# A change to a kernel

A Trainium2 kernel in raw Bass. Each change is traced through the code before it is run; then its result is given, and at the end why.

## The inputs

From the reference program:

~~~python
kernel_name = 'mk_gnn_resnorm_d4_gnn_r8_e02cb1'
~~~

The reference program's inputs, by name, type and shape:

~~~text
x: float32 [6250, 128]
src: int32 [206250]
dst: int32 [206250]
edge_attr_10: float32 [206250, 10]
edge_attr_32: float32 [206250, 32]
edge_attr_4: float32 [206250, 4]
edge_attr_64: float32 [206250, 64]
edge_weight: float32 [206250]
node_vec1: float32 [6250, 1]
L0_gnn_W: float32 [128, 128]
L0_gnn_a: float32 [256, 1]
L1_gnn_agg_W: float32 [128, 128]
L1_gnn_agg_b: float32 [128]
L1_gnn_W: float32 [256, 128]
L1_gnn_b: float32 [128]
L1_gnn_gamma: float32 [128]
L1_gnn_beta: float32 [128]
L2_gnn_W_fc1: float32 [10, 100]
L2_gnn_W_fc2: float32 [100, 128]
L2_gnn_W_sc0: float32 [32, 32]
L2_gnn_W_sc1: float32 [32, 32]
L2_gnn_W_l1_0: float32 [32, 32]
L2_gnn_W_l1_1: float32 [32, 32]
L2_gnn_W_l2_0: float32 [64, 32]
L2_gnn_W_l2_1: float32 [64, 32]
L2_gnn_W_alpha: float32 [64, 1]
L3_gnn_rad_w0: float32 [64, 256]
L3_gnn_rad_b0: float32 [256]
L3_gnn_rad_w1: float32 [256, 128]
L3_gnn_rad_b1: float32 [128]
L3_gnn_sph_w0: float32 [32, 256]
L3_gnn_sph_b0: float32 [256]
L3_gnn_sph_w1: float32 [256, 128]
L3_gnn_sph_b1: float32 [128]
L3_gnn_wq: float32 [128, 128]
L3_gnn_wk: float32 [128, 128]
L3_gnn_wv: float32 [128, 128]
~~~

## The kernel

This version passes the check below. Parts that the changes do not touch are left out, as marked.

~~~python
from contextlib import ExitStack
import concourse.bass as bass
import numpy as np
from concourse import mybir
f32 = mybir.dt.float32
bf16 = mybir.dt.bfloat16
i32 = mybir.dt.int32
f16 = mybir.dt.float16
ALU = mybir.AluOpType
ACT = mybir.ActivationFunctionType
AX = mybir.AxisListType
P = 128
N = 6250
E = 206250
D = 128
NW = -(-N // P)
NP = NW * P
PAD = NP - 1
T = 4
GE = T * P
S = 4
NI = -(-E // (S * GE))
NG = NI * S
# ... lines 24 to 30 left out
HID = 256
SG = 8
NSG = NT // SG
KW = 16
NK = NP // KW
CW = NP // 8
T0 = 5
VB = 8
UB = 3
# ... lines 40 to 42 left out
U_CONV = UB * (NK // VB)
N_CONV = 61
U_ATT = U_CONV + N_CONV
# ... lines 46 to 49 left out
class Steps:
    def __init__(self, eng, sem, base=0):
        self.eng, self.sem, self.base, self.n = eng, sem, base, 0
    def mark(self, ins):
        self.n += 1
        ins.then_inc(self.sem, 1)
    def wait(self):
        self.eng.wait_ge(self.sem, self.base + self.n)
    def wait_for(self, n):
        self.eng.wait_ge(self.sem, self.base + n)
    def do(self, ins):
        self.mark(ins)
        self.wait()
# ... lines 63 to 106 left out
class EdgeCounts:
    def __init__(self, nc, st):
        def sb(name, shape, dt=f32):
            return st.enter_context(nc.sbuf_tensor(f"count_{name}", shape, dt))
        sem = nc.alloc_semaphore
# ... lines 112 to 118 left out
        self.top = sb("top", [P, VB])
# ... lines 120 to 133 left out
def count_hots(nc, dve, c, at, i, v):
    k, b = VB * i + v, v % 2
    word = dve.value_load(at.words[:, bass.ds(k, 1)], min_val=0, max_val=2 ** 31 - 1)
    first = nc.s_assert_within(dve.snap(word & 2047), 0, NT - T0, skip_runtime_bounds_check_because="windows begin at tiles")
# ... lines 138 to 146 left out
    with dve.If(more > 0):
        with dve.Fori(0, more) as j:
            t = nc.s_assert_within(dve.snap(first + j + T0), 0, NT - 1, skip_runtime_bounds_check_because="windows end at tiles")
            dve.wait_ge(c.free_x, 1)
            dve.sem_inc(c.free_x, -1)
            nc.vector.tensor_scalar(c.rows_x[:], at.lanes[:, v], at.row_key[:, bass.ds(t, 1)], None, ALU.is_equal)
            nc.vector.tensor_scalar(c.cols_x[:], at.cols[:], at.col_key[:, bass.ds(t, 1)], None, ALU.is_equal).then_inc(c.hot_done_x, 1)
def count_measure(nc, dve, c, at, i, v):
# ... lines 155 to 159 left out
    dve.sem_inc(c.turn, 1)
    nc.vector.tensor_tensor_reduce(c.shifted[:], at.s1_rows[:], c.gaps[:, v % 2], 1.0, -3e38, ALU.subtract, ALU.max,
                                   c.top[:, v:v + 1]).then_inc(c.measured, 1)
    if v == VB - 1:
        dve.wait_ge(c.measured, 2 + k + 1)
        nc.vector.tensor_copy(at.best[:, bass.ds(VB * i, VB)], c.top[:]).then_inc(c.best_kept, 1)
def count_sums(nc, pe, c, at, i, v):
    k, b = VB * i + v, v % 2
    def tile(rows, cols, first, last):
        for h in range(2):
            ins = nc.tensor.matmul(c.ps[:, b, h, 0:CW // 2], rows, cols[:, h * (CW // 2):(h + 1) * (CW // 2)], start=first, stop=last)
# ... lines 171 to 177 left out
    with pe.If(more > 0):
        with pe.Fori(0, more):
            pe.wait_ge(c.hot_done_x, 1)
            pe.sem_inc(c.hot_done_x, -1)
            tile(c.rows_x[:], c.cols_x[:], False, False).then_inc(c.free_x, 1)
    tile(c.rows[:, b, T0 - 1], c.cols[:, b, T0 - 1], False, True).then_inc(c.counted, 1)
def count_take(nc, act, c, i, v):
    k, b = VB * i + v, v % 2
# ... lines 186 to 188 left out
    nc.scalar.activation(c.counts[:, v % 4].rearrange("p (h c) -> p h c", h=2), ps, ACT.Copy).then_inc(c.copied, 1)
    act.wait_ge(c.measured, k + 1)
    nc.scalar.activation(c.gaps[:, b].rearrange("p (h c) -> p h c", h=2), ps, ACT.Relu, scale=-1e30, bias=c.big[:]).then_inc(c.gap_done, 1)
def count_edges(nc, at, mlp, c_dram):
    with ExitStack() as st:
        c = EdgeCounts(nc, st)
        mlp.psum(nc, st, "count")
        with nc.Block() as block:
            @block.sync
            def _(sp):
                def body(i, first):
                    u = UB * i
                    for v in range(VB):
                        k = VB * i + v
                        if v == 0 and not first:
                            mlp.store(sp, u - 1)
                        if v in (4, 6):
                            mlp.store(sp, u + v // 2 - 2)
                        if v in (1, 4, 6):
                            mlp.load_next(sp, u + v // 2 - (v > 1))
                        sp.wait_ge(c.copied, k + 1)
                        sp.dma_start(c_dram[bass.ds(k * P, P), :], c.counts[:, v % 4]).then_inc(c.stored[v % 4], 16)
                for s in range(4):
                    sp.sem_inc(c.stored[s], 16)
                body(0, True)
                with sp.Fori(1, NK // VB) as i:
                    body(i, False)
                mlp.store(sp, UB * (NK // VB) - 1)
                for s in range(4):
                    sp.wait_ge(c.stored[s], 16 * (2 * (NK // VB) + 1))
                mlp.stored(sp, UB * (NK // VB) - 1)
            @block.tensor
            def _(pe):
                pe.sem_inc(c.counted, 2)
                with pe.Fori(0, NK // VB) as i:
                    u = UB * i
                    for v in range(VB):
# ... lines 226 to 231 left out
                        if v in COUNT_PAIR1:
                            mlp.tensor_first(nc, pe, u + COUNT_PAIR1[v], range(2, 4))
                        count_sums(nc, pe, c, at, i, v)
            @block.scalar
# ... lines 236 to 248 stand in the diff
                dve.sem_inc(c.measured, 2)
                dve.sem_inc(c.best_kept, 1)
                dve.sem_inc(c.free_x, 1)
                dve.sem_inc(c.lanes_moved, 1)
                def body(i, first):
                    for v in range(VB):
                        count_hots(nc, dve, c, at, i, v)
                        if v == VB - 1:
                            dve.wait_ge(c.hot_done, VB * i + v + 1)
                            dve.wait_ge(c.free_x, 1)
                            nc.vector.tensor_scalar(at.lanes[:], at.lanes[:], float(VB * P), None, ALU.add).then_inc(c.lanes_moved, 1)
                        if v > 1:
# ... lines 261 to 276 stand in the diff
        ps = st.enter_context(nc.psum_tensor("best_ps", [P, 4, P], f32))
        by_node = st.enter_context(nc.sbuf_tensor("best_by_node", [wide, 4, KW], f32))
        best_turned = nc.alloc_semaphore("best_turned")
        best_mine = nc.alloc_semaphore("best_mine")
        best_all = nc.alloc_semaphore("best_all")
        with nc.Block() as block:
# ... lines 283 to 288 left out
            def _(dve):
                own = c.own
                own.mark(nc.vector.memset(top[:], -3e38))
# ... lines 292 to 303 left out
def soft_sums(nc, c_dram, s_nodes, s1_dram, wh, top, acc):
# ... lines 305 to 308 left out
    with ExitStack() as st:
        def sb(name, shape, dt=f32):
            return st.enter_context(nc.sbuf_tensor(f"soft_{name}", shape, dt))
# ... lines 312 to 317 left out
        sem = nc.alloc_semaphore
# ... lines 319 to 329 left out
        with nc.Block() as block:
            @block.sync
            def _(sp):
# ... lines 333 to 336 left out
                for p in range(3):
# ... lines 338 to 340 left out
                    sp.dma_start(s1_row[:, 0:wide], s1_dram[firsts[p] * P:firsts[p] * P + wide].partition_broadcast(P)).then_inc(s1_in[p], 16)
                    with sp.Fori(0, rounds) as i:
# ... lines 343 to 346 left out
            def _(dve):
# ... lines 348 to 358 left out
                def take(p):
                    dve.wait_ge(summed, 2 + NW * (p + 1))
                    full = widths[p] // 3
                    of = ps[:, 0:full, 0:3 * (D + 1)]
                    to = acc[:, firsts[p]:firsts[p] + 3 * full].rearrange("p (b n) f -> p b (n f)", n=3)
                    nc.vector.tensor_copy(to, of).then_inc(taken, 1)
                    rest = widths[p] - 3 * full
                    of = ps[:, full, 0:rest * (D + 1)]
                    to = acc[:, firsts[p] + 3 * full:firsts[p] + widths[p]].rearrange("p n f -> p (n f)")
                    nc.vector.tensor_copy(to, of).then_inc(taken, 1)
                    dve.wait_ge(taken, 2 * (p + 1))
                dve.sem_inc(weighed, 3)
                dve.sem_inc(larger, 2)
# ... lines 372 to 384 left out
            def _(act):
                def both(p, w, n, b):
                    wide = widths[p] * P
                    row = s1_row[:, 0:wide]
# ... lines 389 to 391 left out
                    nc.scalar.activation(exps[:, b, 1, 0:wide], row, ACT.Exp, scale=0.2, bias=shift[:, 1, at]).then_inc(exp_done, 1)
# ... lines 393 to 401 left out
            def _(pe):
# ... lines 403 to 407 left out
                pe.sem_inc(summed, 2)
# ... lines 409 to 423 left out
class SpanWork:
    def __init__(self, nc, st, keys, whole, mask):
        def sb(name, shape, dt=f32):
            return st.enter_context(nc.sbuf_tensor(f"span_{name}", shape, dt))
# ... lines 428 to 435 left out
def span_ends(nc, dve, own, work, spans, nodes):
    own.mark(nc.vector.tensor_reduce(work.ends[:, 1], work.by_group, AX.X, ALU.max))
    own.do(nc.vector.tensor_reduce(work.ends[:, 0], work.by_group, AX.X, ALU.min, negate=True))
    dve.sem_inc(work.ends_ready, 1)
# ... lines 440 to 489 left out
        sem = nc.alloc_semaphore
# ... lines 491 to 528 left out
def lane_sums_x(nc, pe, c, s, k, rows):
    reach = Reach(pe, c.spans, k)
    with pe.If(reach.more() > 0):
        before, more = reach.before(), reach.more()
        with pe.Fori(0, more) as j:
# ... lines 534 to 539 left out
def lane_add(nc, dve, c, s, g, k, reach):
    with dve.If(reach.more() > 0):
        before, more = reach.before(), reach.more()
        with dve.Fori(0, more) as j:
# ... lines 544 to 546 left out
            lanes = c.iota[:, 0:P].unsqueeze(1).to_broadcast(shape)
# ... lines 548 to 561 left out
def vector_lane_start(dve, c):
    dve.sem_inc(c.added, 2)
    dve.sem_inc(c.added_x, 1)
def tensor_lane_start(pe, c):
    pe.sem_inc(c.sums_done, S)
    pe.sem_inc(c.sums_done_x, 1)
class EdgeMlp:
    NC = HID // P
    def __init__(self, nc, st, a, w_dram, label):
        def sb(name, shape, dt=f32):
            return st.enter_context(nc.sbuf_tensor(f"{label}_{name}", shape, dt))
        def sem(name):
            return nc.alloc_semaphore(f"{label}_{name}")
        self.a, self.w_dram, NC = a, w_dram, self.NC
        self.feats = sb("feats", [P, GE])
# ... lines 577 to 583 stand in the diff
        self.feats_in = sem("feats_in")
        self.hid_sum = sem("hid_sum")
        self.hid_done = sem("hid_done")
        self.w_sum = sem("w_sum")
# ... lines 588 to 597 stand in the diff
        self.load(sp, 0)
        sp.sem_inc(self.w_stored, 16)
    def begin_tensor(self, pe):
        pe.sem_inc(self.hid_sum, 1)
# ... lines 602 to 612 stand in the diff
    def load(self, sp, u):
        sp.dma_start(self.feats[0:3 * P // 4], self.a["feats"][:, bass.ds(u * GE, GE)]).then_inc(self.feats_in, 16)
    def load_next(self, sp, u):
        sp.wait_ge(self.hid_sum, 1 + 2 * self.NC * (u + 1))
        self.load(sp, u + 1)
    def store(self, sp, u):
        sp.wait_ge(self.w_taken, 1 + u + 1)
        sp.dma_start(self.w_dram[:, bass.ds(u * T * D, T * D)], self.w[:].rearrange("p t f -> p (t f)")).then_inc(self.w_stored, 16)
    def stored(self, sp, u):
        sp.wait_ge(self.w_stored, 16 * (u + 2))
# ... lines 623 to 625 left out
    def tensor_first(self, nc, pe, u, chunks):
        pe.wait_ge(self.feats_in, 16 * (u + 1))
        for m in sorted({n // 2 for n in chunks}):
            pe.wait_ge(self.hid_done, 2 * self.NC * u + 2 * m + 2)
            for n in range(2):
                rows = slice(n * P // 2, (n + 1) * P // 2)
                nc.tensor.matmul(self.hid_ps[:, n], self.w0[rows, m * P:(m + 1) * P], self.feats[rows, :],
                                 start=True, stop=True).then_inc(self.hid_sum, 1)
    def tensor_second(self, nc, pe, u, tiles):
# ... lines 635 to 644 stand in the diff
        if 0 in chunks:
            act.wait_ge(self.w_sum, u + 1)
# ... lines 647 to 657 stand in the diff
                self.tensor_first(nc, pe, u + s // 2, range(2 * self.NC))
            else:
                self.tensor_second(nc, pe, u + s // 2, range(T))
        elif s < 2:
            self.tensor_first(nc, pe, u, range(self.NC * s, self.NC * (s + 1)))
        else:
            self.tensor_second(nc, pe, u, range(T // 2 * (s - 2), T // 2 * (s - 1)))
    def scalar_step(self, nc, act, u, s, per):
        if per == 2:
            if s % 2 == 0:
# ... lines 668 to 678 stand in the diff
        self.load_next(sp, u)
        if per == 2:
            self.store(sp, u)
            self.load_next(sp, u + 1)
def mean_sums(nc, shared, c_dram, x_ext, fours, acc, degree, x, beta, shifted):
# ... lines 684 to 686 left out
    with ExitStack() as st:
        def sb(name, shape, dt=f32):
            return st.enter_context(nc.sbuf_tensor(f"mean_{name}", shape, dt))
        sem = nc.alloc_semaphore
# ... lines 691 to 705 left out
        with nc.Block() as block:
            @block.gpsimd
            def _(pool):
                for b in range(NB):
                    nc.gpsimd.tensor_tensor(chunk(shifted, b), chunk(x, b), beta.unsqueeze(1).to_broadcast([P, R, D]), ALU.add)
            @block.sync
            def _(sp):
                def load(w, m):
                    sp.dma_start(counts[:, m], c_dram[bass.ds(w * P, P), m * wide:(m + 1) * wide]).then_inc(counts_in[m], 16)
                def body(w, last):
                    for m in range(CH):
                        if not last:
                            sp.wait_ge(rest_done, CH * w + m + 1)
                            load(w + 1, m)
                for m in range(CH):
                    load(0, m)
                with sp.Fori(0, NW - 1) as w:
# ... lines 723 to 725 left out
            def _(act):
                def split(w, m):
                    act.wait_ge(counts_in[m], 16 * (w + 1))
                    act.wait_ge(turn_done, 2 * CH * w + 2 * m + 2)
                    nc.scalar.activation(high[:, m], counts[:, m], ACT.Copy, scale=0.25).then_inc(high_done, 1)
                def copy(w, m, h):
# ... lines 732 to 735 left out
                    nc.scalar.activation(turned[:, h, 0:size], turn_ps[:, h, 0:size], ACT.Copy).then_inc(copy_done, 1)
                def body(w, last):
                    for m in range(CH):
                        copy(w, m, 0)
                        if m + 2 < CH:
                            split(w, m + 2)
                        elif not last:
                            split(w + 1, m + 2 - CH)
                        copy(w, m, 1)
                act.sem_inc(copy_done, 2)
                split(0, 0)
                split(0, 1)
                with act.Fori(0, NW - 1) as w:
# ... lines 749 to 751 left out
            def _(dve):
                def split(w, m):
                    dve.wait_ge(high_done, CH * w + m + 1)
                    nc.vector.scalar_tensor_tensor(rest[:, m], counts[:, m], 0.25, high[:, m], ALU.mult, ALU.subtract).then_inc(rest_done, 1)
                def take(w):
                    dve.wait_ge(group_done, 2 + 2 * CH * (w + 1))
                    nc.vector.tensor_copy(win(acc, w), sum_ps[:, 0:D + 1]).then_inc(sum_taken, 1)
                    dve.wait_ge(sum_taken, 1 + w + 1)
                    nc.vector.tensor_scalar(share[:, 0:1], win(acc, w)[:, D:D + 1], 1.0, None, ALU.max).then_inc(degree_done, 1)
                    dve.wait_ge(degree_done, 2 * w + 1)
                    nc.vector.reciprocal(share[:, 1:2], share[:, 0:1]).then_inc(degree_done, 1)
                    dve.wait_ge(degree_done, 2 * w + 2)
                    nc.vector.tensor_scalar(win(acc, w)[:, 0:D], win(acc, w)[:, 0:D], share[:, 1:2], None, ALU.mult)
                    nc.vector.tensor_copy(degree[:, bass.ds(w, 1)], share[:, 1:2])
                def body(w, last):
                    for m in range(CH):
                        if m + 2 < CH:
                            split(w, m + 2)
                        elif not last:
                            split(w + 1, m + 2 - CH)
                    take(w)
                dve.sem_inc(sum_taken, 1)
# ... lines 774 to 779 left out
            def _(pe):
# ... lines 781 to 800 left out
                def body(w, last):
                    for m in range(CH):
                        turn(w, m, 1)
                        sums(w, m, 0)
                        if m + 1 < CH:
                            turn(w, m + 1, 0)
                        elif not last:
                            turn(w + 1, 0, 0)
                        sums(w, m, 1)
                pe.sem_inc(turn_done, 2 * CH)
                pe.sem_inc(group_done, 2)
# ... lines 812 to 815 left out
class MeanLayer:
    def __init__(self, nc, st):
        def sb(name, shape, dt=f32):
            return st.enter_context(nc.sbuf_tensor(f"first_{name}", shape, dt))
# ... lines 820 to 827 left out
        self.ones = sb("ones", [P, P], bf16)
# ... lines 829 to 831 left out
class ConvLayer:
    def __init__(self, nc, st, a):
        def sb(name, shape, dt=f32):
            return st.enter_context(nc.sbuf_tensor(f"second_{name}", shape, dt))
# ... lines 836 to 838 left out
        self.loads = [(self.w_z[:], a["L2_out"].rearrange("(k p) f -> p k f", p=P)), (self.w_qkv[:], a["L3_wqkv"])]
def soft_end(nc, shared, a, acc, tmp, x, wh, stat, first, node_scale):
    sem = nc.alloc_semaphore
# ... lines 842 to 846 left out
    loads = [(first.w_top[:], a["L1_W"][0:D, :]), (first.w_bot[:], a["L1_W"][D:2 * D, :]), (first.w_agg[:], a["L1_aggWT"]),
# ... lines 848 to 850 left out
    with nc.psum_tensor("soft_end_ps", [P, 2, 512], f32) as w_ps, nc.Block() as block:
        @block.sync
        def _(sp):
            for to, of in loads:
                sp.dma_start(to, of).then_inc(weights_in, 16)
            sp.wait_ge(weights_in, 16 * len(loads))
        @block.tensor
        def _(pe):
            pe.wait_ge(weights_in, 16 * len(loads))
            nc.tensor.matmul(w_ps[:, 0, 0:D], first.w_agg[:], first.w_bot[:], start=True, stop=True)
            nc.tensor.matmul(w_ps[:, 1, 0:D], first.b_agg[:].to_broadcast([P, P]), first.w_bot[:], start=True, stop=True).then_inc(both_done, 1)
# ... lines 862 to 920 left out
def mean_nodes(nc, shared, first, ident, x, wh, acc, tmp, stat, degree, node_scale, y_rows):
    with ExitStack() as st:
# ... lines 923 to 930 left out
        sem = nc.alloc_semaphore
# ... lines 932 to 942 left out
        with nc.Block() as block:
# ... lines 944 to 951 left out
            def _(pe):
# ... lines 953 to 957 left out
                def product(w):
# ... lines 959 to 962 left out
                    nc.tensor.matmul(out, first.ones[:], first.b_parts[:], start=False, stop=True).then_inc(agg_made, 1)
# ... lines 964 to 988 left out
            def _(act):
                def copy(w):
# ... lines 991 to 993 left out
                    nc.scalar.activation(turned[:, w % 4], bank[:, w % 4, 0:2 * P], ACT.Copy).then_inc(copy_done, 1)
# ... lines 995 to 1000 left out
                def y(b):
                    for n, size in enumerate((4, R - 4)):
# ... lines 1003 to 1005 left out
                        nc.scalar.activation(turned_y[:, n, 0:size * P], bank_y[:, n, 0:size * P], ACT.Copy).then_inc(copy_done_y, 1)
# ... lines 1007 to 1009 left out
                    for j in range(R):
                        w = R * b + j
                        act.wait_ge(y_made, w + 1)
                        nc.scalar.activation(both[:, b % 2, j], y_ps[:, w % 2, 0:2 * D], ACT.Copy, scale=node_scale[:, 0, w:w + 1]).then_inc(y_out, 1)
# ... lines 1014 to 1056 left out
def conv_nodes(nc, shared, second, ident, x, acc, sums, q_parts, node_scale, kv_rows):
    with ExitStack() as st:
# ... lines 1059 to 1067 left out
        sem = nc.alloc_semaphore
# ... lines 1069 to 1082 left out
        with nc.Block() as block:
# ... lines 1084 to 1139 left out
            def _(act):
                def copy(w):
# ... lines 1142 to 1144 left out
                    nc.scalar.activation(turned[:, w % 4], bank[:, w % 4, 0:2 * P], ACT.Copy).then_inc(copy_done, 1)
                def conv_of(b):
                    if b > 3:
                        act.wait_ge(rows_done, b - 3)
                    for w in range(R * b, R * b + R):
# ... lines 1150 to 1152 left out
                        nc.scalar.activation(conv[:, b % 4, w - R * b], bank[:, w % 4, 2 * P:2 * P + D + 1], ACT.Copy).then_inc(conv_out, 1)
                def qkv_of(b):
                    for n, size in enumerate((4, R - 4)):
# ... lines 1156 to 1158 left out
                        nc.scalar.activation(turned_q[:, n, 0:size * P], bank_q[:, n, 0:size * P], ACT.Copy).then_inc(copy_done_q, 1)
# ... lines 1160 to 1162 left out
                    for j in range(R):
                        w = R * b + j
                        act.wait_ge(q_made, w + 1)
                        nc.scalar.activation(qkv[:, b % 3, j], q_ps[:, w % 2, 0:3 * D], ACT.Copy).then_inc(q_out, 1)
# ... lines 1167 to 1176 left out
            def _(dve):
# ... lines 1178 to 1188 left out
                def leave(b):
                    q = qkv[:, b % 3, :, 0:D]
                    dve.wait_ge(high_done, b + 1)
                    nc.vector.tensor_tensor(q, q, chunk(q_parts, b)[:, :, 0, :], ALU.subtract).then_inc(left, 1)
                def low(b):
                    q = qkv[:, b % 3, :, 0:D]
                    dve.wait_ge(mid_done, b + 1)
                    nc.vector.tensor_tensor(chunk(q_parts, b)[:, :, 2, :], q, chunk(q_parts, b)[:, :, 1, :], ALU.subtract).then_inc(low_done, 1)
# ... lines 1197 to 1245 left out
def begin(nc, st, shared, a, mlp, at, x, wh, s_nodes, s2_rows, spans, lane_iota, own_lane, ident, fours, node_scale,
          lo_dram, ends_dram, words_dram, s_dram):
    def sb(name, shape, dt=f32):
        return st.enter_context(nc.sbuf_tensor(name, shape, dt))
    sem = nc.alloc_semaphore
# ... lines 1251 to 1263 left out
    ends_rows = sb("ends_rows", [NK // 4, 2, NT])
    upward = sb("upward", [NK // 4, NT])
    downward = sb("downward", [NK // 4, NT])
    reach = flat_f[0:NK // 4, 0:NT]
    low = sb("low", [NK // 4, 4])
    span = sb("span", [NK // 4, 3, 4])
# ... lines 1270 to 1275 stand in the diff
    weights_in = sem("weights_in")
    nodes_in = sem("nodes_in")
    iotas_done = sem("iotas_done")
    ident_done = sem("ident_done")
# ... lines 1280 to 1297 left out
    with nc.Block() as block:
        @block.sync
        def _(sp):
# ... lines 1301 to 1315 left out
            for n in range(2):
                sp.dma_start(ends_rows[:, n], ends_dram[n].partition_broadcast(NK // 4)).then_inc(ends_in, 16)
# ... lines 1318 to 1339 left out
        def _(pool):
# ... lines 1341 to 1354 left out
            last = s_nodes[:, NW - 1, 1:2]
# ... lines 1356 to 1377 left out
        def _(act):
            mlp.begin_scalar(act)
            for w in range(NW):
                act.wait_ge(wh_product, w + 1)
                nc.scalar.activation(s_nodes[:, w], ps[:, w % banks, D:D + 2], ACT.Copy)
                nc.scalar.activation(wh[:, w, 0:D], ps[:, w % banks, 0:D], ACT.Copy).then_inc(wh_taken, 1)
        @block.vector
        def _(dve):
# ... lines 1386 to 1393 left out
            dve.sem_inc(ends_ready, 1)
# ... lines 1395 to 1430 left out
def gnn_kernel(nc, a, out):
    top = ExitStack()
    def dram(name, shape, dt=f32):
        return nc.dram_tensor(name, shape, dt).ap()
    def sb(st, name, shape, dt=f32):
        return st.enter_context(nc.sbuf_tensor(name, shape, dt))
    sem = nc.alloc_semaphore
    shared = Names()
    shared.own = Steps(nc.vector, sem("vector_steps_done"))
# ... lines 1440 to 1459 left out
        mlp = EdgeMlp(nc, mlp_scope, a, w_dram, "mlp")
# ... lines 1461 to 1477 left out
        first = MeanLayer(nc, acc_scope)
# ... lines 1479 to 1498 left out
def conv_edges(nc, shared, a, iota, spans, sources, y_dram, acc, after, mlp):
    with ExitStack() as st:
        sem = nc.alloc_semaphore
        def sb(name, shape, dt=f32):
            return st.enter_context(nc.sbuf_tensor(f"conv_{name}", shape, dt))
# ... lines 1504 to 1508 left out
        w1 = sb("w1", [P, 100])
# ... lines 1510 to 1517 left out
        w_ps = st.enter_context(nc.psum_tensor("conv_w_ps", [P, 2, T, D], f32))
# ... lines 1519 to 1533 left out
        def rows_of(n):
            return slice(n * P // 2, n * P // 2 + 10)
        with nc.Block() as block:
            @block.sync
            def _(sp):
                for to, of in [(w1[rows_of(0)], a["L2_fc1"]), (w1[rows_of(1)], a["L2_fc1"]), (w2[:], a["L2_fc2"])]:
# ... lines 1540 to 1543 left out
                for to, of in after.loads:
# ... lines 1545 to 1556 left out
        with nc.Block() as block:
            @block.sync
            def _(sp):
# ... lines 1560 to 1564 left out
                def body(i, unit, first):
                    for p in range(2):
                        sp.wait_ge(hid_sum, S * i + 2 * p + 2)
                        load_scalars(p, S * (i + 1) + 2 * p)
                    if unit:
                        mlp.sync_body(sp, U_CONV + i, 1, first)
                body(0, True, True)
                with sp.Fori(1, N_CONV) as i:
                    body(i, True, False)
                mlp.store(sp, U_ATT - 1)
                with sp.Fori(N_CONV, NI) as i:
                    body(i, False, False)
                mlp.finished(sp, U_ATT - 1)
                for p in range(2):
                    sp.wait_ge(scalars_in[p], 32 * (NI + 1))
            @block.scalar
            def _(act):
# ... lines 1582 to 1588 stand in the diff
                        if s < 2 or not last:
# ... lines 1590 to 1604 stand in the diff
                def take(s, g):
                    nc.gpsimd.tensor_copy(stage[:, s], sources[:, bass.ds(g * T, T)]).then_inc(staged, 1)
                def body(i, first, last=False):
                    for s in range(S):
                        g = S * i + s
                        if s < 2 or not last:
                            if s >= 2:
                                pool.wait_ge(gathered[s - 2], 16 * (T - 1) * (i + 1))
                                pool.wait_ge(gathered_last[s - 2], 16 * (i + 1))
                            elif not first:
                                pool.wait_ge(gathered[s + 2], 16 * (T - 1) * i)
                                pool.wait_ge(gathered_last[s + 2], 16 * i)
                            take((s + 2) % S, g + 2)
                        pool.wait_ge(staged, g + 1)
                        pool.wait_ge(rows_used, S * i + s + 1)
                        pool.sem_inc(turn, 1)
                        for t in range(T):
                            pool.indirect_dma_start(
                                rows[:, s, t, :], None, y_dram,
                                bass.IndirectOffsetOnAxis(ap=stage[:, s, t:t + 1], axis=0)).then_inc((gathered[s] if t < T - 1 else gathered_last[s]), 16)
                        pool.wait_ge(gathered[s], 16 * (T - 1) * (i + 1))
                take(0, 0)
                take(1, 1)
                body(0, True)
                with pool.Fori(1, NI - 1) as i:
                    body(i, False)
                body(NI - 1, False, True)
            @block.tensor
            def _(pe):
                def first(s, count):
                    pe.wait_ge(scalars_in[s // 2], 32 * count)
                    n = s % 2
                    nc.tensor.matmul(hid_ps[0:100], w1[rows_of(n)], scalars[rows_of(n), s // 2, :], start=True, stop=True).then_inc(hid_sum, 1)
                def second(g, s):
                    pe.wait_ge(hid_done, g + 1)
                    for t in range(T):
                        ins = nc.tensor.matmul(w_ps[:, s % 2, t, :], hid[:, s, t * P:(t + 1) * P], w2[:], start=True, stop=True)
# ... lines 1642 to 1651 left out
                def body(i, early, unit):
                    for s in range(S):
                        g = S * i + s
                        pe.wait_ge(hid_done, g + 4)
                        first(s, i + 2)
                        pe.wait_ge(msg_done, 1 + g + 1)
                        second(g + 2, (s + 2) % S)
                        lane_sums(nc, pe, c, s, g, 2 * i + s // 2, msgs[:, s])
                        if s == 2:
                            turns(i, 1)
                        elif s == 0 and not early:
                            turns(i - 1, S - 1)
                        if unit:
                            mlp.tensor_step(nc, pe, U_CONV + i, s, 1)
                body(0, True, True)
                with pe.Fori(1, N_CONV) as i:
                    body(i, False, True)
                with pe.Fori(N_CONV, NI) as i:
                    body(i, False, False)
                turns(NI - 1, S - 1)
            @block.vector
            def _(dve):
                def message(i, s):
                    g = S * i + s
                    own = Steps(dve, own_done, (i * S + s) * 4)
                    msg = msgs[:, s]
                    hs = harm[:, bass.ds(g * T, T), :]
                    w = w_ps[:, s % 2].rearrange("p t (k u) -> p t k u", k=4)
                    y0 = rows[:, s, :, 0:MUL]
                    y1 = rows[:, s, :, MUL:D].rearrange("p t (c u) -> p t c u", c=3)
                    sh1 = hs[:, :, 1:4].unsqueeze(3).to_broadcast([P, T, 3, MUL])
# ... lines 1683 to 1685 left out
                    own.mark(nc.vector.tensor_tensor(t11[:], y1, sh1, ALU.mult))
                    dve.wait_ge(w_done, g + 1)
                    own.mark(nc.vector.tensor_tensor(scaled[:], w[:, :, 0:2], hs[:, :, 0:1].unsqueeze(3).to_broadcast([P, T, 2, MUL]), ALU.mult))
                    own.mark(nc.vector.tensor_tensor(t01[:], w[:, :, 2], y0, ALU.mult))
                    own.wait_for(2)
                    m10 = msg[:, :, 5 * MUL:].rearrange("p t (c u) -> p t c u", c=3)
                    nc.vector.tensor_tensor(m10, scaled[:, :, 1].unsqueeze(2).to_broadcast([P, T, 3, MUL]), y1, ALU.mult)
                    nc.vector.tensor_tensor(msg[:, :, 0:MUL], scaled[:, :, 0], y0, ALU.mult).then_inc(rows_used, 1)
                    own.wait_for(1)
                    own.mark(nc.vector.tensor_reduce(dot[:], t11[:].rearrange("p t c u -> p t u c"), AX.X, ALU.add))
                    own.wait_for(3)
                    m01 = msg[:, :, 2 * MUL:5 * MUL].rearrange("p t (c u) -> p t c u", c=3)
                    nc.vector.tensor_tensor(m01, t01[:].unsqueeze(2).to_broadcast([P, T, 3, MUL]), sh1, ALU.mult)
# ... lines 1699 to 1703 left out
                def body(i, first, unit):
                    for s in range(S):
                        message(i, s)
                        if s == 1 and not first:
# ... lines 1708 to 1715 stand in the diff
                vector_lane_start(dve, c)
# ... lines 1717 to 1723 stand in the diff
def attention_edges(nc, a, iota, own_lane, spans, sources, lo_dram, w_dram, q_parts, spare, kv_dram, acc, mlp):
    with ExitStack() as st:
        sem = nc.alloc_semaphore
        def sb(name, shape, dt=f32):
            return st.enter_context(nc.sbuf_tensor(f"att_{name}", shape, dt))
        c = LaneSums(nc, st, "att", iota, spans, acc, D, banks=2)
        mlp.psum(nc, st, "att")
        twos = 98
        assert U_ATT + 2 * twos == NG
        def unit_of(i):
            return U_ATT + 2 * i
# ... lines 1735 to 1770 left out
        with nc.Block() as block:
            @block.sync
            def _(sp):
                def load_lanes(s, g):
                    sp.dma_start(lanes[:, s], lo_dram[bass.ds(g * GE, GE)].partition_broadcast(P)).then_inc(lanes_in[s], 16)
# ... lines 1776 to 1782 left out
                def body(i, per, first):
                    for s in range(S):
                        load_w(s, S * i + s)
                        sp.wait_ge(hot_t_done, S * i + s + 1)
                        load_lanes(s, S * (i + 1) + s)
                    if per:
                        mlp.sync_body(sp, unit_of(i), per, first)
                body(0, 2, True)
                rounds = [1, 52, 75, 88, 95, twos]
                for r0, r1 in zip(rounds, rounds[1:]):
                    if r0 > 1:
                        mlp.stored(sp, S * r1 - 1)
                    with sp.Fori(r0, r1) as i:
                        body(i, 2, False)
                mlp.store(sp, NG - 1)
                mlp.finished(sp, NG - 1)
                with sp.Fori(twos, NI - 1) as i:
                    body(i, 0, False)
                for s in range(S):
                    load_w(s, S * (NI - 1) + s)
            @block.scalar
            def _(act):
                def copy_q(g, s):
# ... lines 1806 to 1825 stand in the diff
                    nc.gpsimd.tensor_copy(stage[:, s], sources[:, bass.ds(g * T, T)]).then_inc(staged, 1)
                def body(i, first, last=False):
                    for s in range(S):
                        g = S * i + s
                        if s < 2 or not last:
                            if s >= 2:
                                pool.wait_ge(gathered[s - 2], 16 * (T - 1) * (i + 1))
                                pool.wait_ge(gathered_last[s - 2], 16 * (i + 1))
                            elif not first:
                                pool.wait_ge(gathered[s + 2], 16 * (T - 1) * i)
                                pool.wait_ge(gathered_last[s + 2], 16 * i)
                            take((s + 2) % S, g + 2)
                        pool.wait_ge(staged, g + 1)
                        pool.wait_ge(msg_done, S * i + s + 1)
                        pool.sem_inc(turn, 1)
                        for t in range(T):
                            pool.indirect_dma_start(
                                kv_rows[:, s, t, :], None, kv_dram,
                                bass.IndirectOffsetOnAxis(ap=stage[:, s, t:t + 1], axis=0)).then_inc((gathered[s] if t < T - 1 else gathered_last[s]), 16)
                        pool.wait_ge(gathered[s], 16 * (T - 1) * (i + 1))
                take(0, 0)
                take(1, 1)
                body(0, True)
                with pool.Fori(1, NI - 1) as i:
                    body(i, False)
                body(NI - 1, False, True)
            @block.tensor
            def _(pe):
# ... lines 1854 to 1865 left out
                def pick_q_x(k, s):
                    reach = Reach(pe, spans, k)
                    with pe.If(reach.more() > 0):
                        before, more = reach.before(), reach.more()
                        done = pe.snap(2 * before + more * (s % 2))
                        with pe.Fori(0, more) as j:
# ... lines 1872 to 1878 left out
                def body(i, first, per, last=False):
                    for s in range(S):
                        g, k = S * i + s, 2 * i + s // 2
                        if s < 2 or not last:
                            pe.wait_ge(q_copied, g + 1)
                            pick(g + 2, (s + 2) % S, k + 1)
                        pick_q_x(k, s)
                        if per == 2 and s % 2 == 0:
                            mlp.tensor_first(nc, pe, unit_of(i) + s // 2, range(2))
                        if s > 0:
                            sums(i, s - 1)
                        elif not first:
                            sums(i - 1, S - 1)
                        if s == 3:
                            turns(i, 1)
                        elif s == 1 and not first:
                            turns(i - 1, S - 1)
                        if per == 2 and s % 2 == 0:
                            mlp.tensor_first(nc, pe, unit_of(i) + s // 2, range(2, 4))
                        elif per:
                            mlp.tensor_step(nc, pe, unit_of(i), s, per)
                pe.sem_inc(q_done, 1)
                pe.sem_inc(q_done_x, 1)
# ... lines 1902 to 1905 left out
                with pe.Fori(1, twos) as i:
                    body(i, False, 2)
                with pe.Fori(twos, NI - 1) as i:
                    body(i, False, 0)
                body(NI - 1, False, 0, True)
                sums(NI - 1, S - 1)
                turns(NI - 1, S - 1)
            @block.vector
            def _(dve):
# ... lines 1915 to 1929 left out
                def q_of_turns(reach, k, s, g):
                    with dve.If(reach.more() > 0):
                        before, more = reach.before(), reach.more()
                        done = dve.snap(2 * before + more * (s % 2))
                        with dve.Fori(0, more) as j:
                            n = dve.snap(done + j)
                            own = Steps(dve, masked, 5 * n)
# ... lines 1937 to 1939 left out
                            for m, test in enumerate((ALU.is_equal, ALU.not_equal)):
                                own.mark(nc.vector.tensor_scalar(in_turn[:, m], spans.turn[:, bass.ds(g * T, T)], iota[:, bass.ds(j + 1, 1)], None, test))
# ... lines 1942 to 1944 left out
                            own.mark(nc.vector.tensor_tensor(q, q, in_turn[:, 1].unsqueeze(2).unsqueeze(3).to_broadcast([P, T, 2, D // 2]), ALU.mult))
                            here = msgs[:, s]
                            own.do(nc.vector.tensor_tensor(here, q_ps[:, 2], over(in_turn[:, 0], [P, T, D], 2), ALU.mult))
                            dve.sem_inc(q_taken_x, 1)
# ... lines 1949 to 1952 left out
                def body(i, first, last, per):
                    own = Steps(dve, own_done, i * (4 * S))
                    for s in range(S):
                        g, k = S * i + s, 2 * i + s // 2
                        if s % 2 == 1 and not last:
                            q_windows(s // 2, k + 2, g)
                        if s < 1 or not last:
# ... lines 1960 to 1963 left out
                        own.mark(nc.vector.tensor_tensor(qk[:], w_rows[:, s], kv_rows[:, s, :, 0:D], ALU.mult))
# ... lines 1965 to 1971 left out
                        nc.vector.tensor_tensor(msgs[:, s].rearrange("p t (h d) -> p t h d", h=HEADS), v,
                                                over(alpha[:], [P, T, HEADS, HD], 3), ALU.mult).then_inc(msg_done, 1)
                        if s == 1 and not first:
# ... lines 1975 to 1982 stand in the diff
                dve.wait_ge(cut_in, 16)
                nc.vector.tensor_scalar(cut[:], cut[:], 1.0 / 64.0, None, ALU.mult).then_inc(cut_scaled, 1)
                dve.wait_ge(cut_scaled, 1)
                for k in range(2):
                    both_windows(q_both[:, k], Reach(dve, spans, k), k, 0, q_near, k + 1).then_inc(q_ready, 1)
                for s in range(S - 1):
                    dve.wait_ge(lanes_in[s], 16)
                    nc.vector.tensor_scalar(hot_t[:, s], lanes[:, s], own_lane[:], None, ALU.is_equal).then_inc(hot_t_done, 1)
# ... lines 1991 to 1997 stand in the diff
                add(NI - 1, S - 1)
def laid_out(inputs):
    z = {k: np.asarray(v) for k, v in inputs.items()}
# ... lines 2001 to 2037 left out
    w00, w11, w01, w10 = np.split(z["L2_gnn_W_fc2"], 4, axis=1)
# ... lines 2039 to 2048 left out
    o["w1"] = in_turn(z["L3_gnn_rad_w1"], z["L3_gnn_sph_w1"])
    o["b0"] = in_turn(z["L3_gnn_rad_b0"].reshape(-1), z["L3_gnn_sph_b0"].reshape(-1)).reshape(2 * HID // P, P).T
    o["rad_b1"], o["sph_b1"] = z["L3_gnn_rad_b1"], z["L3_gnn_sph_b1"]
# ... lines 2052 to 2062 left out
~~~

## The check

Each version is built for the chip and then run in the instruction-level simulator with its race detector on. The run must end, and the outputs must be finite and agree with the reference within bounds. A version can fail by a data race, a semaphore race, a deadlock, NaN or inf, wrong values, a read of memory that it has not written, or a refusal by the build. The simulator fills memory that was never written with NaN and refuses most reads of bytes that still belong to an earlier tile. The race detector takes semaphore waits and drains, with what follows from them, as order. Queue order serves between TensorE's matmuls and transposes, except in the row-tile case below; on another engine it does not order a compute instruction's write after an earlier compute instruction's read, whatever the distance. It also counts as data races, when nothing orders them, two engines on one PSUM bank and 32-partition quadrant, reads included; two matmuls from different row tiles of one tiling mode into one bank and quadrant; and two Pool instructions in which different Q7 cores both read or both write the same 16 partitions, the cores being counted from each operand's start partition. A wait on an engine's compute instruction covers its earlier compute instructions. Most reads of SBUF or PSUM bytes last written under another tensor's name are refused, padding included.

## Change 1, to the kernel above

~~~diff
--- before.py
+++ after.py
@@ -236,13 +236,21 @@
             def _(act):
                 act.sem_inc(c.gap_done, 2)
                 act.wait_ge(c.big_set, 1)
-                with act.Fori(0, NK // VB) as i:
+                def body(i, first):
                     for v in range(VB):
                         if v in COUNT_PAIR0:
                             mlp.scalar(nc, act, UB * i + COUNT_PAIR0[v], range(2))
                         if v in COUNT_PAIR1:
                             mlp.scalar(nc, act, UB * i + COUNT_PAIR1[v], range(2, 4))
                         count_take(nc, act, c, i, v)
+                        if v == 0 and not first:
+                            mlp.take(nc, act, UB * i - 1)
+                        if v in (4, 6):
+                            mlp.take(nc, act, UB * i + v // 2 - 2)
+                body(0, True)
+                with act.Fori(1, NK // VB) as i:
+                    body(i, False)
+                mlp.take(nc, act, UB * (NK // VB) - 1)
             @block.vector
             def _(dve):
                 nc.vector.memset(c.big[:], 1e30).then_inc(c.big_set, 1)
@@ -261,16 +269,11 @@
                             count_measure(nc, dve, c, at, i, v - 2)
                         elif not first:
                             count_measure(nc, dve, c, at, i - 1, VB - 2 + v)
-                        if v == 0 and not first:
-                            mlp.vector(nc, dve, UB * i - 1)
-                        if v in (4, 6):
-                            mlp.vector(nc, dve, UB * i + v // 2 - 2)
                 body(0, True)
                 with dve.Fori(1, NK // VB) as i:
                     body(i, False)
                 for v in range(VB - 2, VB):
                     count_measure(nc, dve, c, at, NK // VB - 1, v)
-                mlp.vector(nc, dve, UB * (NK // VB) - 1)
 def best_edge(nc, c, ident, best, s2_rows, top):
     wide = NK // 4
     with ExitStack() as st:
@@ -577,7 +580,9 @@
         self.w0 = sb("w0", [P, HID])
         self.w1 = sb("w1", [P, 2 * NC, D])
         self.b0 = sb("b0", [P, 2 * NC])
-        self.b1 = sb("b1", [P, 2, D])
+        self.b1_parts = sb("b1_parts", [P, D], bf16)
+        self.ones = sb("ones", [P, P], bf16)
+        self.split = sem("bias_split")
         self.hid = sb("hid", [P, 2 * NC, GE])
         self.w = sb("w", [P, T, D])
         self.loaded = sem("loaded")
@@ -588,10 +593,11 @@
         self.w_taken = sem("w_taken")
         self.w_stored = sem("w_stored")
         loads = [(self.w0[:], a["w0"]), (self.b0[:], a["b0"]),
-                 (self.w1[:], a["w1"].rearrange("(k p) f -> p k f", p=P)),
-                 (self.b1[:, 0, :], a["rad_b1"].partition_broadcast(P)),
-                 (self.b1[:, 1, :], a["sph_b1"].partition_broadcast(P))]
+                 (self.w1[:], a["w1"].rearrange("(k p) f -> p k f", p=P))]
         self.loads = loads
+    def biases(self, b1):
+        self.b1 = b1
+        self.loads += [(b1[:, 0, :], self.a["rad_b1"].partition_broadcast(P)), (b1[:, 1, :], self.a["sph_b1"].partition_broadcast(P))]
     def begin_sync(self, sp):
         for to, of in self.loads:
             sp.dma_start(to, of).then_inc(self.loaded, 16)
@@ -602,11 +608,20 @@
         pe.sem_inc(self.w_sum, 1)
     def begin_scalar(self, act):
         act.sem_inc(self.hid_done, 2)
+        act.sem_inc(self.w_taken, 1)
     def begin_vector(self, nc, dve):
         nc.vector.memset(self.feats[3 * P // 4:], 0.0)
         dve.wait_ge(self.loaded, 16 * len(self.loads))
-        dve.sem_inc(self.w_taken, 1)
-        nc.vector.tensor_tensor(self.b1[:, 0], self.b1[:, 0], self.b1[:, 1], ALU.add)
+        own = Steps(dve, self.split)
+        own.mark(nc.vector.memset(self.ones[:], 1.0))
+        own.mark(nc.vector.memset(self.b1_parts[:], 0.0))
+        own.do(nc.vector.tensor_tensor(self.b1[:, 0], self.b1[:, 0], self.b1[:, 1], ALU.add))
+        for n in range(3):
+            row = slice(32 * n, 32 * n + 1)
+            for m in range(n + 1):
+                own.do(nc.vector.tensor_copy(self.b1_parts[row], self.b1[row, 0]))
+                if m < n:
+                    own.do(nc.vector.tensor_tensor(self.b1[row, 0], self.b1[row, 0], self.b1_parts[row], ALU.subtract))
     def psum(self, nc, st, name):
         bank = st.enter_context(nc.psum_tensor(f"{name}_mlp", [P, 3, GE], f32))
         self.hid_ps, self.w_ps = bank[:, 0:2], bank[:, 2]
@@ -635,10 +650,11 @@
         if 0 in tiles:
             pe.wait_ge(self.hid_done, 2 + 2 * self.NC * (u + 1))
             pe.wait_ge(self.w_taken, u + 1)
+            nc.tensor.matmul(self.w_ps, self.ones[:], self.b1_parts[:].unsqueeze(1).to_broadcast([P, T, D]), start=True, stop=False)
         for t in tiles:
             for n in range(2 * self.NC):
                 ins = nc.tensor.matmul(self.w_ps[:, t * D:(t + 1) * D], self.hid[:, n, t * P:(t + 1) * P], self.w1[:, n, :],
-                                       start=n == 0, stop=n == 2 * self.NC - 1)
+                                       start=False, stop=t == T - 1 and n == 2 * self.NC - 1)
         if T - 1 in tiles:
             ins.then_inc(self.w_sum, 1)
     def scalar(self, nc, act, u, chunks):
@@ -647,11 +663,10 @@
         for n in chunks:
             act.wait_ge(self.hid_sum, 1 + 2 * self.NC * u + n + 1)
             nc.scalar.activation(self.hid[:, n], self.hid_ps[:, n % 2], ACT.Silu, bias=self.b0[:, n:n + 1]).then_inc(self.hid_done, 1)
-    def vector(self, nc, dve, u):
-        dve.wait_ge(self.w_sum, 1 + u + 1)
-        dve.wait_ge(self.w_stored, 16 * (u + 1))
-        nc.vector.tensor_tensor(self.w[:], self.w_ps.rearrange("p (t f) -> p t f", t=T),
-                                self.b1[:, 0].unsqueeze(1).to_broadcast([P, T, D]), ALU.add).then_inc(self.w_taken, 1)
+    def take(self, nc, act, u):
+        act.wait_ge(self.w_sum, 1 + u + 1)
+        act.wait_ge(self.w_stored, 16 * (u + 1))
+        nc.scalar.activation(self.w[:].rearrange("p t f -> p (t f)"), self.w_ps, ACT.Copy).then_inc(self.w_taken, 1)
     def tensor_step(self, nc, pe, u, s, per):
         if per == 2:
             if s % 2 == 0:
@@ -668,11 +683,11 @@
                 self.scalar(nc, act, u + s // 2, range(2 * self.NC))
         elif s < 2:
             self.scalar(nc, act, u, range(self.NC * s, self.NC * (s + 1)))
-    def vector_step(self, nc, dve, u, s, per, first):
+    def take_step(self, nc, act, u, s, per, first):
         if s == 0 and not first:
-            self.vector(nc, dve, u - 1)
+            self.take(nc, act, u - 1)
         elif s == 2 and per == 2:
-            self.vector(nc, dve, u)
+            self.take(nc, act, u)
     def sync_body(self, sp, u, per, first):
         if not first:
             self.store(sp, u - 1)
@@ -1270,6 +1285,7 @@
     span_i = sb("span_i", [NK // 4, 4], i32)
     s_lines = sb("s_lines", [NW, 2, P])
     work = SpanWork(nc, st, at.row_key[:], src[:], eighth[:])
+    mlp.biases(sb("mlp_b1", [P, 2, D]))
     ps = st.enter_context(nc.psum_tensor("wh_ps", [P, banks + 1, 4 * P], f32))
     s_ps = st.enter_context(nc.psum_tensor("s_ps", [P, 2, P], f32))
     flat_in = sem("flat_in")
@@ -1582,7 +1598,7 @@
                 def silu(g, s):
                     act.wait_ge(hid_sum, g + 1)
                     nc.scalar.activation(hid[:, s], hid_ps[0:100], ACT.Silu, scale=10 ** -0.5).then_inc(hid_done, 1)
-                def body(i, unit, last=False):
+                def body(i, unit, first=False, last=False):
                     for s in range(S):
                         act.wait_ge(w_done, S * i + s + 1)
                         silu(S * (i + 1) + s, s)
@@ -1590,15 +1606,19 @@
                             lane_hot(nc, act, c, (s + 2) % S, S * i + s + 2)
                         if unit:
                             mlp.scalar_step(nc, act, U_CONV + i, s, 1)
+                            if s == 1 and not first:
+                                mlp.take(nc, act, U_CONV + i - 1)
                 for g in range(S):
                     silu(g, g)
                 for g in range(2):
                     lane_hot(nc, act, c, g, g)
-                with act.Fori(0, N_CONV) as i:
+                body(0, True, True)
+                with act.Fori(1, N_CONV) as i:
                     body(i, True)
+                mlp.take(nc, act, U_ATT - 1)
                 with act.Fori(N_CONV, NI - 1) as i:
                     body(i, False)
-                body(NI - 1, False, True)
+                body(NI - 1, False, False, True)
             @block.gpsimd
             def _(pool):
                 pool.wait_ge(sources_in, 16)
@@ -1708,8 +1728,6 @@
                             add(i - 1, S - 1)
                         if s == 3:
                             add(i, 1)
-                        if unit and s == 1 and not first:
-                            mlp.vector(nc, dve, U_CONV + i - 1)
                 dve.sem_inc(rows_used, S)
                 dve.sem_inc(msg_done, 1)
                 dve.wait_ge(harm_in, 64)
@@ -1717,7 +1735,6 @@
                 body(0, True, True)
                 with dve.Fori(1, N_CONV) as i:
                     body(i, False, True)
-                mlp.vector(nc, dve, U_ATT - 1)
                 with dve.Fori(N_CONV, NI) as i:
                     body(i, False, False)
                 add(NI - 1, S - 1)
@@ -1806,20 +1823,23 @@
                     act.wait_ge(q_done, 1 + g + 1)
                     act.wait_ge(msg_done, g + 1)
                     nc.scalar.activation(q_rows[:, s], in_halves(q_ps[:, s % 2]), ACT.Copy).then_inc(q_copied, 1)
-                def body(i, per, last=False):
+                def body(i, per, first=False, last=False):
                     for s in range(S):
                         lane_hot(nc, act, c, s, S * i + s)
                         if s < 2 or not last:
                             copy_q(S * i + s + 2, (s + 2) % S)
                         if per:
+                            mlp.take_step(nc, act, unit_of(i), s, per, first)
                             mlp.scalar_step(nc, act, unit_of(i), s, per)
                 copy_q(0, 0)
                 copy_q(1, 1)
-                with act.Fori(0, twos) as i:
+                body(0, 2, True)
+                with act.Fori(1, twos) as i:
                     body(i, 2)
+                mlp.take(nc, act, NG - 1)
                 with act.Fori(twos, NI - 1) as i:
                     body(i, 0)
-                body(NI - 1, 0, True)
+                body(NI - 1, 0, False, True)
             @block.gpsimd
             def _(pool):
                 def take(s, g):
@@ -1975,8 +1995,6 @@
                             add(i - 1, S - 1)
                         if s == 3:
                             add(i, 1)
-                        if per:
-                            mlp.vector_step(nc, dve, unit_of(i), s, per, first)
                 dve.sem_inc(msg_done, S)
                 dve.sem_inc(q_taken_x, 1)
                 vector_lane_start(dve, c)
@@ -1991,7 +2009,6 @@
                 body(0, True, False, 2)
                 with dve.Fori(1, twos) as i:
                     body(i, False, False, 2)
-                mlp.vector(nc, dve, NG - 1)
                 with dve.Fori(twos, NI - 1) as i:
                     body(i, False, False, 0)
                 body(NI - 1, False, True, 0)
~~~

### Trace

1. Hunks in order.
- Count phase, scalar queue: the loop is peeled into `body(0, True)` plus `Fori(1, NK // VB)`, `mlp.take` follows `count_take` at v=0 (not first), 4 and 6, and a final take is added.
- Count phase, vector queue: the matching `mlp.vector` calls go.
- `EdgeMlp.__init__`: `b1` is replaced by `b1_parts` and `ones` (bf16) and semaphore `split`. `biases(b1)` appends two loads.
- `begin_scalar` takes over the first `w_taken` increment. `begin_vector` builds the split.
- `tensor_second`: a bias matmul opens the `w_ps` bank and the others use `start=False`.
- `vector` becomes `take` on ScalarE, and `vector_step` becomes `take_step`.
- `begin` allocates `mlp_b1`.
- Conv and attention: scalar bodies get `first`, takes and final takes; vector calls go.

2. Bias split. `begin_vector` waits `loaded >= 16 * len(self.loads)`. `biases` runs before the Block of `begin`, and `+=` extends the list that `begin_sync` iterates, so five loads are issued and 80 is awaited. Marks: ones 1, parts 2, add 3, with a wait on 3. Row 0: one copy, high. Row 32: copy high, subtract, copy mid. Row 64: high, subtract, mid, subtract, low. Each is an `own.do`, so every same-engine read-after-write and write-after-read has a semaphore wait; the count ends at 3+1+3+5=12. Both subtract inputs start in the same quadrant (at 32 or 64), so the different-quadrant hazard does not arise. The other rows are 0.0 from the memset. Nothing is read unwritten.

3. Who sees `ones` and `b1_parts`? They belong to the `mlp` object, written in the `begin` Block and first read on another engine by `tensor_second` in `count_edges`, a later Block; the vector queue has waited for its own last write before leaving the earlier one. `b1` itself is used nowhere after `begin_vector`, so ending its scope with `begin` leaves no late reader. The name `mlp_b1` is free, because the class no longer allocates it. Growth is 512 bytes per partition in `begin` and negative elsewhere.

4. Bias value. `ones.T @ b1_parts` gives in every output row the sum over partitions, which is high+mid+low, with four copies over T by a zero step. Three bf16 pieces carry about the 24 bits of fp32. Passing code already sends a `to_broadcast` stationary operand and an `ones` × `b_parts` product through the PE. The output `w_ps` is [P, 512] and the moving operand [P, 4, 128]: 512 elements each, one bank. Both operands are bf16 in SBUF, which is legal.

5. Accumulation. Does the new opening spoil the group? The bank is 2 KiB, exactly `w_ps`. By the Trainium skill's PSUM page, `start=True` clears the bits over that bank and all written quadrants and sets them on all 512 columns, so the 16 fp32 matmuls with `start=False` add. In conv, tiles 0–1 run at s=2 and 2–3 at s=3; `0 in tiles` opens only once, and nothing else targets bank 2 between them. `tensor_first` writes banks 0 and 1 from its 64-row tiles. `stop` is only on the last matmul; that flag has no effect on the chip. The stale-bit question is closed by the opening matmul.

6. `w_taken` and `w_ps`. The count starts at 1 from ACT, and each take adds 1 from ACT. PE for unit u waits `w_taken >= u + 1`, meaning takes up to u-1. ACT waits `w_sum >= u + 2`, meaning `tensor_second(u)` ended. So PE and ACT are never on bank 2 together. `w` is rewritten after `w_stored >= 16 * (u + 1)`: unit 0 meets 16 from the sync increment, and unit u needs store u-1. The store waits `w_taken >= u + 2`. All increments of `w_taken` come from ACT, its `sem_inc` first and after it only the takes' activations, so no semaphore race.

7. Count deadlock question. ACT at v=4, first trip: `count_take(4)`, then `take(0)`. SP at v=4 does `store(0)` before `copied >= 5`, so it waits for ACT past `count_take(4)`. ACT's slot v%4=0 was stored at v=0, which SP has already issued. At v=6 `take(1)` needs store 0, issued by SP at v=4. At i=1, v=0, `take(2)` needs store 1, issued at v=6. SP's `load_next` at v=4 asks only for PE's firsts of unit 1. The remaining edge is PE's `tensor_second(1)`, which needs `take(0)`, which in turn needs `counted` of v=4. It would cycle only if PE ran that second before `count_sums(4)`. Its place (lines 226 to 231) and `COUNT_PAIR0/1` (lines 40 to 42) are left out. `load_next(sp, 1)` at v=4 shows firsts of unit 1 belong around v≤4, and the second comes after the ACT silu of those; a place after v=4 is consistent but not printed. Final unit: `take(UB * (NK // VB) - 1)` follows the loop, matching SP's last store.

8. Conv. U_CONV = 3·(NK//VB). NW=49, NP=6272, NK=392, so 49 trips and U_CONV=147, U_ATT=208. Trip i=0: no take, and PE's second(147) at s=2 waits 148, supplied by the count phase's takes 0..146 plus 1. Trip i=1: ACT s=0 does scalar(148, chunks 0,1) with `w_sum >= 149`, which is second(147) from the PE trip before. ACT s=1 does chunks 2,3 then take(147), and PE s=2 waits for it. PE at s=2 also needs `hid_done >= g + 4` = 4i+6, whose silu ran at ACT s=1 ahead of the take. SP's `store(u - 1)` waits this take; the take waits store u-2, from the previous trip or, at i=1, from the count phase. Last: i=60, then take(207), before which PE s=3 needs silu 4i+6, issued at ACT s=2. No cycle. `body(NI - 1, False, False, True)` sets `last` properly.

9. Attention. Trip i, u=208+2i. ACT s=0: `copy_q(4i+2)` needs the PE pick of trip i, which is already after second(u-1) at PE trip i-1, s=3; so take(u-1) finds its sum. It precedes scalar(u), and PE s=1 second(u) waits it. ACT s=2: take(u), then scalar(u+1); PE s=3 uses it. Take(u) needs store(u-1), which SP issues after its eight loads and before `store(u)`; those loads depend on the vector queue and not on ACT s=2. Feats for u+1 are loaded before `store(u)`. Trip 97 ends at unit 403; `take(nc, act, NG - 1)` is 403. NG=404, so the final SP store matches.

10. Removed vector waits. DVE lost waits on `w_sum` and `w_stored`, and PE lost an order behind DVE through `w_taken`. Did other buffers lean on it? Conv trips from `N_CONV` and attention trips from `twos` run identical message code with no MLP step, as do most v values in the count. The edge code therefore has waits of its own. `b1` on DVE is gone too, so no reader is orphaned.

11. Weighing. No race, value fault or illegal operand appears in the printed lines. The riskiest new access is ACT's read of `w_ps` against PE's new opening matmul, closed by `pe.wait_ge(self.w_taken, u + 1)`. The leading residual risk is a cycle in the count phase through the unprinted place of `tensor_second`, followed by the matmul's 2-D output with 3-D moving shape at build. The forecast is a pass.

Verdict before the run: it passes the check (chance of passing: 82 in 100).

### Result

The version passed the check. It also gave the right result on a Trainium2 chip.

## Why change 1 passed

A near version was refused by the build:

~~~text
AssertionError: ran out of SBUF while allocating tensor att_msgs (dt.float32[128, 4, 4, 128]); need 8192B, have 7040B (base=222304, top=229344)
  line 2078, in kernel: gnn_kernel(nc, aps, out)
  line 1512, in gnn_kernel: attention_edges(nc, a, lane_iota, own_lane, node_span, sources, lo_dram, w_dram, q_parts, acc[:, 0:2 * S * T, 3 * D // 2:], kv_dram, sums, mlp)
  line 1769, in attention_edges: msgs = sb("msgs", [P, S, T, D])
  line 1746, in sb: return st.enter_context(nc.sbuf_tensor(f"att_{name}", shape, dt))
~~~

From that version to this one (the hunks that bear on the fault; 2 others are left out):

~~~diff
--- before.py
+++ after.py
@@ -620,9 +620,7 @@
             row = slice(32 * n, 32 * n + 1)
             for m in range(n + 1):
-                own.do(nc.vector.tensor_copy(self.b1_parts[row, 0], self.b1[row, 0]))
+                own.do(nc.vector.tensor_copy(self.b1_parts[row], self.b1[row, 0]))
                 if m < n:
-                    own.do(nc.vector.tensor_tensor(self.b1[row, 0], self.b1[row, 0], self.b1_parts[row, 0], ALU.subtract))
-        for t in range(1, T):
-            own.do(nc.vector.tensor_copy(self.b1_parts[:, t], self.b1_parts[:, 0]))
+                    own.do(nc.vector.tensor_tensor(self.b1[row, 0], self.b1[row, 0], self.b1_parts[row], ALU.subtract))
     def psum(self, nc, st, name):
         bank = st.enter_context(nc.psum_tensor(f"{name}_mlp", [P, 3, GE], f32))
@@ -653,9 +651,9 @@
             pe.wait_ge(self.hid_done, 2 + 2 * self.NC * (u + 1))
             pe.wait_ge(self.w_taken, u + 1)
-            nc.tensor.matmul(self.w_ps, self.ones[:], self.b1_parts[:].rearrange("p t f -> p (t f)"), start=True, stop=False)
+            nc.tensor.matmul(self.w_ps, self.ones[:], self.b1_parts[:].unsqueeze(1).to_broadcast([P, T, D]), start=True, stop=False)
         for t in tiles:
             for n in range(2 * self.NC):
                 ins = nc.tensor.matmul(self.w_ps[:, t * D:(t + 1) * D], self.hid[:, n, t * P:(t + 1) * P], self.w1[:, n, :],
-                                       start=False, stop=n == 2 * self.NC - 1)
+                                       start=False, stop=t == T - 1 and n == 2 * self.NC - 1)
         if T - 1 in tiles:
             ins.then_inc(self.w_sum, 1)
@@ -1288,4 +1286,5 @@
     s_lines = sb("s_lines", [NW, 2, P])
     work = SpanWork(nc, st, at.row_key[:], src[:], eighth[:])
+    mlp.biases(sb("mlp_b1", [P, 2, D]))
     ps = st.enter_context(nc.psum_tensor("wh_ps", [P, banks + 1, 4 * P], f32))
     s_ps = st.enter_context(nc.psum_tensor("s_ps", [P, 2, P], f32))
~~~

The version holds because it keeps little bias storage alive until attention. The near version kept `self.b1` (2·128·4 = 1024 bytes per partition), a four-copy `b1_parts` (4·128·2 = 1024) and `ones` (256) in the `EdgeMlp` object: 2304 bytes. Its message shows `att_msgs` needing 8192 bytes with 7040 left, 1152 short.

Here `self.b1_parts = sb("b1_parts", [P, D], bf16)` takes 256 bytes and `ones` 256. `mlp.biases(sb("mlp_b1", [P, 2, D]))` allocates the fp32 biases under `begin`, not in that object. The persistent 512 bytes are 1792 fewer, which covers the shortfall with 640 over at that allocation. The unchanged kernel kept 1024 bytes of `b1`, so by the same sum it had 128 over.

The rule, that live SBUF tensors must fit, comes from the message. `to_broadcast([P, T, D])` supplies the four copies without storage.

Arithmetic holds too: the opening `start=True` matmul covers the whole bank of `w_ps`, and later ones use `start=False`, matching the PSUM page's flag rule. `pe.wait_ge(self.w_taken, u + 1)` keeps that opening behind ScalarE's read. The result on the chip agrees.

The trace in hindsight. The forecast was right. Steps 5 and 6 closed the accumulation and bank risks. Step 3 gave the right space change, 512 more in `begin` and less elsewhere, but formed no total, so the tightest limit, space at `att_msgs`, never entered step 11's ranking. The recounts of 12 split marks, 16 accumulating matmuls, units 147, 208 and 403 all agree with the code. Step 7 rested on left-out lines for the place of `tensor_second`, and step 9 partly on unprinted waits behind the SP loads. The pass settles both doubts of step 11: no cycle in the count phase, and the 2-D output with a 3-D moving operand is accepted.

To carry over. When a change adds constants to an object that lives through several phases, add up its persistent bytes for the fullest phase, and check that setup-only operands are allocated in the setup scope and not read after it.
